# A change to a kernel

A Trainium2 kernel in raw Bass. Each change is traced through the code before it is run; then its result is given, and at the end why.

## The inputs

The reference program's inputs, by name, type and shape:

~~~text
L0_attn_x: float32 [2, 1024, 256]
L0_attn_slope_rate: float32 [16, 1, 1]
L0_attn_W_qkvu: float32 [1024, 256]
L0_attn_W_out: float32 [256, 256]
L0_ffn_wg: float32 [8, 256]
L0_ffn_sh_gate: float32 [512, 256]
L0_ffn_sh_up: float32 [512, 256]
L0_ffn_sh_down: float32 [256, 512]
L0_ffn_ex_gate: float32 [8, 512, 256]
L0_ffn_ex_up: float32 [8, 512, 256]
L0_ffn_ex_down: float32 [8, 256, 512]
L0_c: float32 [2, 256]
L0_wmod: float32 [256, 1536]
~~~

## The kernel

This version passes the check below. Parts that the changes do not touch are left out, as marked.

~~~python
import numpy as np
from contextlib import ExitStack
import concourse.bass as bass
from concourse import mybir
P = 128
B, S, D = 2, 1024, 256
KD = D // P
NH, DH = 16, 16
HP = P // DH
NT = B * S // P
NC = S // P
NE, FF, NSH = 8, 512, 8
KF = FF // P
TOP = 2
PIECE = KD * FF
NPIECE = 3
SLOT = 2 * NPIECE * PIECE
SHARED_AT = NE * SLOT + 4 * NH * P
NG = TOP * NT + NE - 1
ROW = 2 * D + 4
ACC = B * S + P
LN_EPS, RMS_EPS = 1e-5, 1e-6
GT = 4
XPOOL = 3
RT_PICKED, RT_DONE = 17, 35
def build(nc, t):
    f32, bf16, i32, u32 = mybir.dt.float32, mybir.dt.bfloat16, mybir.dt.int32, mybir.dt.uint32
    ALU, ACT, AX = mybir.AluOpType, mybir.ActivationFunctionType, mybir.AxisListType
    ctx = ExitStack()
    with ctx:
        def sb(name, shape, dt=f32):
            return ctx.enter_context(nc.sbuf_tensor(name, shape, dt))
        def sem(name):
            return ctx.enter_context(nc.semaphore(name))
# ... lines 35 to 37 left out
        def in_att(n):
            at[0] += n
            return att[:, at[0] - n:at[0]]
# ... lines 41 to 45 left out
        wqkvu = in_att(KD * 4 * D).rearrange("p (k n) -> p k n", k=KD)
        sp = in_att(NH * P).bitcast(bf16).rearrange("p (a j h n) -> p a j h n", a=2, j=4, h=4)
        utok = in_att(2 * D).rearrange("p (a n) -> p a n", a=2)
        vp = in_att(2 * D).bitcast(bf16).rearrange("p (a b n) -> p a b n", a=2, b=2)
        xres = sb("xres", [P, NT, D])
        h2s = sb("h2s", [P, NT, ROW], bf16)
        w_parts = sb("w_hl", [P, KD * 4 * D])
        w_hl = w_parts[:].bitcast(bf16).rearrange("p (a k n) -> p a k n", a=2, k=KD)
# ... lines 54 to 56 left out
        def keep(name):
            return kept[:, kept_at[name]:kept_at[name] + KEPT_PARTS[name]]
# ... lines 59 to 76 left out
        mv2 = sb("mv2", [P, 2, 2])
        rs2 = sb("rs2", [P, 2, 6])
# ... lines 79 to 83 left out
        def carve(n, dt=f32):
            words = n if dt == f32 else n // 2
            used[0] += words
            return tmp[:, used[0] - words:used[0]] if dt == f32 else tmp[:, used[0] - words:used[0]].bitcast(dt)
        def two(n=D):
            return carve(2 * n).rearrange("p (a n) -> p a n", a=2)
        def two_t():
            return carve(2 * D).rearrange("p (a k n) -> p a k n", a=2, k=KD)
# ... lines 92 to 95 left out
        ytok, sq, yT, xn2, h2, h2T = two(), two(), two_t(), two(), two(), two_t()
# ... lines 97 to 99 left out
        sg = [carve(FF) for _ in range(2)]
# ... lines 101 to 106 left out
        sd = score[:, NH * P:2 * NH * P].rearrange("p (j h n) -> p j h n", j=4, h=4)
        def stage(x, q):
            if isinstance(x, int):
                at_ = (x + 1) * SLOT + 2 * q * PIECE
                return wx[:, at_:at_ + 2 * PIECE].bitcast(f32)
            return wx[:].bitcast(f32)[:, bass.ds((x + 1) * (SLOT // 2) + q * PIECE, PIECE)]
# ... lines 113 to 115 left out
        def route(n, dt=f32):
            rused[0] += n
            a = rt[:, rused[0] - n:rused[0]]
            return a if dt == f32 else a.bitcast(dt)
        def route3(dt=f32):
            return route(NT * NE, dt).rearrange("p (t e) -> p t e", t=NT)
        lm, ex, pr, eq, pick, m1, m2, pr2, pos = (route3() for _ in range(9))
# ... lines 123 to 136 left out
        onesb = sb("onesb", [P, P], bf16)
        jt = sb("jt", [1, NG])
        cbc = h2s[:].rearrange("p t d -> p (t d)").bitcast(f32)[:, KD * 6 * D:KD * (6 * D + B * P)].rearrange(
            "p (k b n) -> p k b n", k=KD, b=B)
        wout = h2s[:].rearrange("p t d -> p (t d)").bitcast(f32)[:, KD * (6 * D + B * P):KD * (7 * D + B * P)].rearrange(
            "p (k n) -> p k n", k=KD)
        ps = ctx.enter_context(nc.psum_tensor("ps", [P, 8, 512], f32))
        tabs = h2T.rearrange("p a k n -> p (a k n)")
        lag, causal, posn = tabs[:, 0:P], tabs[:, P:2 * P], tabs[:, 2 * P:3 * P + 1]
        early = sd.rearrange("p j h n -> p (j h n)").rearrange("p (a b c n) -> p a b c n", a=2, b=B, c=2)
        sgn, mag = early[:, 0], early[:, 1]
        def half(bank, at, n=P):
            return ps[:, bank, at:at + n]
        names = ("w c0 c mod z0 z1 lz v0 a0 v1 a1 v2 p2 v3 mc mr vm va st mv sdv rs nm xn tp he "
                 "qkp kh qkr qe ue "
                 "wo wqh wql hl qf ql qs vp vr vb vl kp kd qd yt yte sh slo s sdm sg oe u umm kvv in_ sq y a r0 r x1 bs mv2 sd2 rc2 nm2 xn2 ha h h2 hi lo "
                 "tb hte lg le out cc ccb ge "
                 "cva cvd cvp fill ws wh wl rt rex rp sc1 sc2 mt2 "
                 "xt xe g u2 sl hh hi2 lo2 ht he2 yd ye acc gw gy meta0").split()
        s = {n: sem("s_" + n) for n in names}
        s_xg = [sem(f"s_xg{i}") for i in range(2)]
        s_x = [sem(f"s_xin{g}") for g in range(NT // GT)]
        s_st = [sem(f"s_st{i}") for i in range(2)]
        s_ld = [sem(f"s_ld{q}") for q in range(NPIECE)]
        s_qb = [sem(f"s_qb{i}") for i in range(2)]
        TURN_BANKS = (0, 1, 6, 7)
        PASSES = ((0, 0), (0, 1), (1, 0))
        block = ctx.enter_context(nc.Block())
        def late(c, b, k):
            c, b = c - (k + 1 - b) // 2, (b + k) % 2
            if isinstance(c, int) and not (0 <= c < NC):
                return None
            return 2 * c + b, c + NC * b, b
        def steps(eng, step, ahead=(), peel=NC):
            for c in range(3):
                for b in range(2):
# ... lines 173 to 177 left out
                for b in range(2):
                    step(c, b)
            for i, (c, b) in enumerate(((NC, 0), (NC, 1), (NC + 1, 0))):
                if ahead and ahead[i]:
                    ahead[i]()
                step(c, b)
        def wait(eng, name, value):
            if not isinstance(value, int) or value > 0:
                eng.wait_ge(s[name] if isinstance(name, str) else name, value)
        def loop(eng, count, body):
            body(0)
            with eng.Fori(1, count) as i:
                body(i)
        def cols(tile):
            return bass.ts(tile, P)
        NF = NT + NG
        LO, MID, HI = 6, NT - 2, NT + 6
        LAST = HI + (NF - HI - 2) // 2 * 2
        def attention_over(e):
            e.wait_ge(s["le"], NT)
            e.wait_ge(s["lo"], NT)
            e.wait_ge(s["kvv"], KD * NT)
        def pipeline(eng, step, between=None, begin=-1):
            for f in range(-1, LO):
                if f >= begin:
                    step(f, f % 2)
                if between:
                    between(f)
            with eng.Fori(LO, MID, 2) as f:
                for j in range(2):
                    step(f + j, j, False)
# ... lines 209 to 215 left out
        def tile_at(f, k, p, routed):
            if isinstance(f, int):
                g = f - k
                return (g, g % 2, g >= NT) if 0 <= g < NF else None
            return f - k, (p - k) % 2, routed
        def late_rows(f):
            return isinstance(f, int) and f == NT - 1
        def inner_free(e, g, routed):
            if routed and not (isinstance(g, int) and g < NT + 2):
                wait(e, "ht", g - NT - 1)
            else:
                wait(e, "yd", g - 1)
        def place(g, p):
            c = (g - p) // 2
            return c + NC * p
        def weights(part, low):
            return low * NPIECE * PIECE + part * PIECE
        @block.sync
        def _(e):
            xin = t["x"].rearrange("(t p) d -> p t d", p=P)
            for g in range(NT // GT):
                e.dma_start(xres[:, GT * g:GT * (g + 1), :], xin[:, GT * g:GT * (g + 1), :]).then_inc(s_x[g], 16)
            e.dma_start(wmod[:], t["wmod"]).then_inc(s["mod"], 16)
            e.dma_start(wqkvu, t["wqkvu"]).then_inc(s["w"], 16)
            e.dma_start(wout, t["wout"]).then_inc(s["wo"], 16)
            for q in range(NPIECE):
                e.dma_start(early_stage[:, q * PIECE:(q + 1) * PIECE], t["wexp"][NSH, :, q, :]).then_inc(s["ws"], 16)
            e.wait_ge(s["ws"], 16 * NPIECE)
            e.wait_ge(s["z0"], 2)
            zeros = qbd[0].rearrange("p k h a n -> p (k h a n)").bitcast(u32)
# ... lines 246 to 254 left out
            def step(c, b):
# ... lines 256 to 259 left out
                if isinstance(c, int) and n == 0:
                    e.wait_ge(s["ql"], 2 * KD * B)
                    e.wait_ge(s["z0"], 2)
                if isinstance(c, int) and n == 2:
                    e.wait_ge(s["ql"], 2 * KD * NT // GT)
                wait(e, "s", 4 * n - 4)
                for h in range(HP):
                    rows = slice(h * DH, (h + 1) * DH)
                    e.dma_start(qbd[b][rows, :, h].rearrange("p k a n -> p k (a n)"),
                                q_hl[rows, :, bass.ds(tile, 1)].rearrange("p k t a n -> p k (t a n)")).then_inc(s_qb[b], 16)
            steps(e, step)
            def load_expert(x):
                for q in range(NPIECE):
                    if x:
                        e.wait_ge(s_ld[q], 16 * x)
                    e.dma_start(stage(x, q), t["wexp"][x, :, q, :]).then_inc(s_ld[q], 16)
            def load_rows(g, p, routed):
                if routed:
# ... lines 278 to 282 left out
                    e.dma_start(xg[p].bitcast(u32).unsqueeze(1),
                                t["xg"].rearrange("(j p) d -> p j d", p=P)[:, bass.ds(row, 1), :]).then_inc(s_xg[p], 16)
                else:
                    if isinstance(g, int) and g < 2:
                        e.wait_ge(s["lo"], g + 1)
                        e.wait_ge(s["tp"], NT)
                    wait(e, "xe", g - 1)
                    e.dma_start(xg[p][:, 0:2 * D].unsqueeze(1), h2s[:, bass.ds(place(g, p), 1), 0:2 * D]).then_inc(s_xg[p], 16)
            def store_shared(g, p):
                wait(e, "ye", g + 1)
                e.dma_start(t["acc"][0:B * S, :].rearrange("(t p) d -> p t d", p=P)[:, bass.ds(place(g, p), 1), :],
                            yb[p].unsqueeze(1)).then_inc(s_st[p], 16)
            load_rows(0, 0, False)
            load_rows(1, 1, False)
            e.wait_ge(s["vp"], NT)
            e.wait_ge(s["qd"], NT)
            e.wait_ge(s["y"], NT)
            e.wait_ge(s["sg"], 4 * NT)
            load_expert(0)
            load_expert(1)
            e.wait_ge(s["lo"], NT)
            for x in range(NE):
                for g in range(2 * x + 2, 2 * x + 4):
# ... lines 306 to 330 left out
        def _(e):
# ... lines 332 to 334 left out
            for k in range(KD):
                e.wait_ge(s["wqh"], k + 1)
                e.tensor_tensor(w_hl[:, 1, k], wqkvu[:, k], w_hl[:, 0, k], ALU.subtract).then_inc(s["wql"], 1)
            for q in range(NPIECE):
                e.wait_ge(s["wh"], q + 1)
                at_ = SHARED_AT
                e.tensor_tensor(wx[:, at_ + weights(q, 1):at_ + weights(q, 1) + PIECE],
                                early_stage[:, q * PIECE:(q + 1) * PIECE],
                                wx[:, at_ + weights(q, 0):at_ + weights(q, 0) + PIECE], ALU.subtract).then_inc(s["wl"], 1)
            def prepare(n, tile, p):
                if isinstance(n, int) and n == 2:
                    e.wait_ge(s["ql"], 2 * KD * NT // GT)
                wait(e, "in_", n - 1)
                parts = q_hl[:, :, bass.ds(tile, 1)]
                e.tensor_tensor(qdec[:, p].unsqueeze(2), parts[:, :, :, 0], parts[:, :, :, 1], ALU.add).then_inc(s["qs"], 1)
                wait(e, "qs", n + 1)
                e.tensor_tensor(qdec[:, p], qdec[:, p], dq[:, :, :], ALU.mult).then_inc(s["qd"], 1)
            def step(c, b):
                nx, me, pp = (late(c, b, k) for k in (-1, 0, 3))
                if me is not None:
                    n, tile, p = me
                    wait(e, "vr", 3 * n + 2)
                    wait(e, "sg", 4 * n - 4)
                    e.tensor_tensor(vp[:, p, 1], vtok[:, p, :], vp[:, p, 0], ALU.subtract).then_inc(s["vl"], 1)
                if pp is not None:
                    w, tile, p = pp
                    wait(e, "xn2", w + 1)
                    e.tensor_tensor(xn2[:, p], xn2[:, p], modr[:, p, 2], ALU.mult).then_inc(s["ha"], 1)
                    wait(e, "ha", w + 1)
                    wait(e, "tb", w - 1)
                    wait(e, "hi", w - 1)
                    e.tensor_tensor(h2[:, p], xn2[:, p], modr[:, p, 1], ALU.add).then_inc(s["h2"], 1)
                if nx is not None:
                    prepare(*nx)
                if pp is not None:
                    wait(e, "hi", w + 1)
                    wait(e, "h2", w + 1)
                    e.tensor_tensor(h2s[:, bass.ds(tile, 1), D:2 * D], h2[:, p:p + 1, :],
                                    h2s[:, bass.ds(tile, 1), 0:D], ALU.subtract).then_inc(s["lo"], 1)
            e.wait_ge(s["ql"], 2 * KD * B)
            e.wait_ge(s["p2"], 1)
            prepare(0, 0, 0)
            steps(e, step, peel=NC - 1)
            attention_over(e)
            e.memset(dst_i[:], 0)
            def split_low(x):
                q = NPIECE - 1
                e.wait_ge(s["cva"], NPIECE * (x + 1))
                wait(e, "cvp", x)
                at_ = x * SLOT
                e.tensor_tensor(wx[:, at_ + weights(q, 1):at_ + weights(q, 1) + PIECE], stage(x, q),
                                wx[:, at_ + weights(q, 0):at_ + weights(q, 0) + PIECE], ALU.subtract).then_inc(s["cvp"], 1)
            def dispatch(which, tiles):
                for n in tiles:
                    e.indirect_dma_start(t["xg"], bass.IndirectOffsetOnAxis(ap=(idx1, idx2)[which][:, n:n + 1], axis=0),
                                         h2s[:, n, :].bitcast(u32), None).then_inc(s[("sc1", "sc2")[which]], 16)
# ... lines 391 to 400 left out
            for g in range(NG):
                e.wait_ge(s["meta0"], g + 1)
                e.wait_ge(s["ye"], NT + g + 1)
                if g:
                    e.wait_ge(s["acc"], 16 * g)
                e.indirect_dma_start(t["acc"], bass.IndirectOffsetOnAxis(ap=dst_i[:, g:g + 1], axis=0),
                                     yb[g % 2], None, compute_op=ALU.add).then_inc(s["acc"], 16)
        @block.scalar
        def _(e):
            e.dma_start(cT[:], t["cT"]).then_inc(s["c0"], 16)
            e.dma_start(kept[:], t["kept"]).then_inc(s["c"], 16)
            e.dma_start(tabs[:, 0:3 * P + 1], t["decay_tables"]).then_inc(s["c"], 16)
            e.dma_start(jt[:], t["jt"]).then_inc(s["cc"], 16)
            e.wait_ge(s["c0"], 16)
            e.activation(cs[:], cT[:], ACT.Silu).then_inc(s["a0"], 1)
            e.wait_ge(s["mv"], NT)
            e.activation(rs1[:, 0, :], mv1[:, :, 1], ACT.Sqrt, bias=epst[:, 0:1]).then_inc(s["sdv"], 1)
            e.wait_ge(s["w"], 16)
            for k in range(KD):
                e.activation(w_hl[:, 0, k], wqkvu[:, k], ACT.Copy).then_inc(s["wqh"], 1)
            e.wait_ge(s["mc"], 1)
            for i in range(NT // GT):
                b, g = i % B, i // B + NT // GT // B * (i % B)
                e.wait_ge(s["tp"], GT * (i + 1))
                for k in range(KD):
                    wait(e, "hl", KD * (i - B) + k + 1 if i >= B else 0)
                    for dst in (whole[:, 2 * b + k], h_hl[:, 0, k, g * GT * P:(g + 1) * GT * P]):
                        e.activation(dst, ps[:, TURN_BANKS[2 * b + k], :], ACT.Identity,
                                     scale=modc[:, 1, k, b:b + 1], bias=modc[:, 0, k, b:b + 1]).then_inc(s["he"], 1)
                if 0 < i <= NPIECE:
                    at_, q = SHARED_AT, i - 1
                    e.wait_ge(s["ws"], 16 * NPIECE)
                    e.activation(wx[:, at_ + weights(q, 0):at_ + weights(q, 0) + PIECE],
                                 early_stage[:, q * PIECE:(q + 1) * PIECE], ACT.Copy).then_inc(s["wh"], 1)
            e.wait_ge(s["v0"], 6)
            e.wait_ge(s["v1"], 2)
            for h in range(NH):
                e.activation(decay[:, h, :], lag[:, :], ACT.Exp, scale=nsl[:, h:h + 1]).then_inc(s["a1"], 1)
            for k in range(KD):
                e.activation(dq[:, k, :], posn[:, 0:P], ACT.Exp, scale=nsl[:, NH + k:NH + k + 1])
                e.activation(bdec[:, k:k + 1], posn[:, P - 1:P], ACT.Exp, scale=nsl[:, NH + k:NH + k + 1]).then_inc(s["a1"], 1)
            e.activation(dk[:, :, :], slr.unsqueeze(2).to_broadcast([P, NH, DH]), ACT.Exp,
                         scale=npos[:, 0:1]).then_inc(s["p2"], 1)
            e.wait_ge(s["wl"], NPIECE)
            def queries_keys(i):
                for b in range(B):
                    g = i + NT // GT // B * b
                    for j in range(2 * KD):
# ... lines 449 to 451 left out
                        if isinstance(done, int) and not done:
                            e.wait_ge(s["hl"], KD * NT // GT)
                        else:
                            e.wait_ge(s["ql"], 2 * KD * done - 2 * KD + j + 1)
                        e.activation(whole[:, j], src, ACT.Silu).then_inc(s["qf"], 1)
                        if j < KD:
                            e.activation(q_hl[:, j, bass.ts(g, GT), 0], src.rearrange("p (t n) -> p t n", t=GT), ACT.Silu).then_inc(s["qe"], 1)
# ... lines 459 to 462 left out
            def step_attention(c, b):
                me, va, pr, pp = (late(c, b, k) for k in range(4))
                def high(j):
                    if me is not None:
                        wait(e, "sdm", 4 * n + j + 1)
                        wait(e, "sg", 4 * n + j - 3)
                        e.activation(sp[:, 0, j], sd[:, j], ACT.Copy).then_inc(s["sh"], 1)
                if me is not None:
                    n, tile, p = me
                    wait(e, "vp", n + 1)
                    wait(e, "sg", 4 * n - 4)
                    wait(e, "u", n - 1)
                    e.activation(vtok[:, p, :], half(0, 0, D), ACT.Copy).then_inc(s["vr"], 1)
                    e.activation(vp[:, p, 0], half(0, 0, D), ACT.Copy).then_inc(s["vr"], 1)
                    wait(e, "y", n - 1)
                    e.activation(utok[:, p], half(0, D, D), ACT.Copy).then_inc(s["vr"], 1)
                if pr is not None:
                    m, _, q = pr
                    wait(e, "yt", m + 1)
                    wait(e, "a", m - 1)
                    e.activation(yT[:, q], half(7, D, D).rearrange("p (k n) -> p k n", k=KD), ACT.Copy).then_inc(s["yte"], 1)
                high(0)
                if pr is not None:
                    wait(e, "sq", m + 1)
                    e.activation(rs2[:, q, 0:1], rs2[:, q, 5:6], ACT.Sqrt, scale=1.0 / D, bias=epst[:, 1:2]).then_inc(s["r0"], 1)
                if pp is not None:
                    w, place_w, r = pp
                    wait(e, "h2", w + 1)
                    e.activation(h2s[:, bass.ds(place_w, 1), 0:D], h2[:, r:r + 1, :], ACT.Copy).then_inc(s["hi"], 1)
                high(1)
                if pp is not None:
                    wait(e, "tb", w + 1)
                    wait(e, "lg", w - 1)
                    e.activation(h2T[:, r], half(4, 0, D).rearrange("p (k n) -> p k n", k=KD), ACT.Copy).then_inc(s["hte"], 1)
                high(2)
                if pr is not None:
                    wait(e, "mv2", m + 1)
                    e.activation(rs2[:, q, 2:3], mv2[:, q, 1:2], ACT.Sqrt, bias=epst[:, 0:1]).then_inc(s["sd2"], 1)
                if va is not None:
                    v, _, q = va
                    wait(e, "y", v + 1)
                    wait(e, "r0", v - 1)
                    e.activation(sq[:, q], half(5, 0, D), ACT.Square, accum_out=rs2[:, q, 5:6]).then_inc(s["sq"], 1)
                high(3)
                if pp is not None:
                    wait(e, "lg", w + 1)
                    e.activation(logit[:, bass.ds(place_w, 1), :], half(4, D, NE).unsqueeze(1), ACT.Copy).then_inc(s["le"], 1)
            def split_high(x, q):
                wait(e, "cvd", NPIECE * x)
                e.wait_ge(s_ld[q], 16 * x + 16)
                e.activation(wx[:, bass.ds(x * SLOT + weights(q, 0), PIECE)], stage(x, q), ACT.Copy).then_inc(s["cva"], 1)
            def step(f, p, routed=None):
                if (y := tile_at(f, 2, p, routed)) and y[2]:
                    g, q, _ = y
                    wait(e, "ht", g - NT + 1)
                    if not isinstance(g, int) or g >= NT + 2:
                        wait(e, "yd", g - 1)
                    e.activation(hsT[q], ps[:, 5, :].bitcast(bf16), ACT.Copy).then_inc(s["he2"], 1)
                if (y := tile_at(f, 2, p, routed)) and y[2]:
                    g, q, _ = y
# ... lines 523 to 525 left out
                    e.activation(gbw[q].unsqueeze(1), modr[:, 0, 3:4, :], ACT.Copy,
                                 scale=wrow[:, 0, bass.ds(g - NT, 1)]).then_inc(s["gw"], 1)
                if (y := tile_at(f, 0, p, routed)):
                    g, q, _ = y
                    shared = not y[2]
                    wait(e, "g", g + 1)
                    wait(e, "hh", g - 1)
                    e.activation(sg[q], ps[:, 1 + 2 * q, :], ACT.Silu).then_inc(s["sl"], 1)
                    if shared and q == 1:
                        split_high((g - 1) // 2, 2)
# ... lines 536 to 539 left out
                    if isinstance(g, int) and g == 0:
                        e.wait_ge(s["a"], NT)
                    e.activation(hs[q][:, 0:FF], hf[q], ACT.Copy).then_inc(s["hi2"], 1)
                    if shared and q == 0 and not (isinstance(g, int) and g == 0):
                        split_high(g // 2, 1)
            def first_inner():
                e.wait_ge(s["u"], NT)
                e.wait_ge(s["in_"], NT)
                step(0, 0)
            def extra(f):
                if f == -1:
                    e.wait_ge(s["rt"], 2)
                    e.activation(ex, lm, ACT.Exp).then_inc(s["rex"], 1)
                if f == 0:
                    split_high(0, 0)
                    split_high(0, 1)
# ... lines 556 to 558 left out
        def _(e):
            e.memset(epst[:, 0:1], LN_EPS).then_inc(s["v1"], 1)
            e.memset(epst[:, 1:2], RMS_EPS).then_inc(s["v1"], 1)
            for g in range(NT // GT):
                e.wait_ge(s_x[g], 16)
                for i in range(GT * g, GT * (g + 1)):
                    e.bn_stats(st1[:, i, :], xres[:, i, :]).then_inc(s["st"], 1)
            e.wait_ge(s["st"], NT)
            for i in range(NT):
# ... lines 568 to 574 left out
            def split_inputs(i):
                b, g = i % B, i // B + NT // GT // B * (i % B)
                for k in range(KD):
                    e.wait_ge(s["he"], 2 * (KD * i + k + 1))
                    part = slice(g * GT * P, (g + 1) * GT * P)
                    e.tensor_tensor(h_hl[:, 1, k, part], whole[:, 2 * b + k], h_hl[:, 0, k, part], ALU.subtract).then_inc(s["hl"], 1)
            def normalise(i):
                for b in range(B):
                    if i:
                        split_inputs(b)
                    for j in range(GT):
                        n = GT * (B * i + b) + j
                        tile = GT * (i + NT // GT // B * b) + j
                        wait(e, "tp", n - 3)
                        e.tensor_scalar(xn[:, j:j + 1, :], xres[:, bass.ds(tile, 1), :], rs1[:, 1, bass.ds(tile, 1)],
                                        rs1[:, 2, bass.ds(tile, 1)], ALU.mult, ALU.add).then_inc(s["xn"], 1)
            normalise(0)
            e.wait_ge(s["c"], 32)
# ... lines 593 to 602 left out
            e.tensor_copy(modc[:, 0], pm[:, 0])
            e.tensor_scalar(modc[:, 1], pm[:, 1], 1.0, None, ALU.add).then_inc(s["mc"], 1)
            normalise(1)
            split_inputs(2)
            split_inputs(3)
            e.wait_ge(s["mr"], 2)
            for b in range(B):
                src = ps[:, 2 + 2 * b:4 + 2 * b, :].rearrange("p a (c n) -> p (a c) n", c=2)
                e.tensor_copy(modr[:, b, 1:2, :], src[:, 1:2])
                e.tensor_scalar(modr[:, b, 2:3, :], src[:, 2:3], 1.0, None, ALU.add).then_inc(s["vm"], 1)
                for j in (0, 3):
                    e.tensor_scalar(sgn[:, b, j // 3, :], src[:, j], 0.0, 2.0, ALU.is_ge, ALU.mult).then_inc(s["va"], 1)
                    e.wait_ge(s["va"], 2 * b + j // 3 + 1)
                    e.scalar_tensor_tensor(out=mag[:, b, j // 3, :], in0=sgn[:, b, j // 3, :], scalar=-1.0,
                                           in1=src[:, j], op0=ALU.add, op1=ALU.mult).then_inc(s["vb"], 1)
            e.wait_ge(s["vb"], 2 * B)
            e.tensor_scalar(mag, mag, 0.25, None, ALU.max).then_inc(s["vb"], 1)
            e.wait_ge(s["vb"], 2 * B + 1)
            for b in range(B):
                for j in (0, 3):
                    e.scalar_tensor_tensor(out=modr[:, b, j, :], in0=sgn[:, b, j // 3, :], scalar=-1.0,
                                           in1=mag[:, b, j // 3, :], op0=ALU.add, op1=ALU.mult).then_inc(s["vm"], 1)
            e.wait_ge(s["vm"], 3 * B)
            e.wait_ge(s["wo"], 16)
            for b in range(B):
                e.tensor_tensor(woutg[:, b], wout, modr[:, b, 0:1, :].to_broadcast([P, KD, D]), ALU.mult).then_inc(s["v3"], 1)
            e.wait_ge(s["a1"], NH)
            e.tensor_tensor(decay, decay, causal[:, :].unsqueeze(1).to_broadcast([P, NH, P]), ALU.mult).then_inc(s["lz"], 1)
            with e.Fori(0, NT // GT // B) as i:
                for b in range(B):
                    g = i + NT // GT // B * b
                    for j in range(2 * KD):
                        e.wait_ge(s["qe"], 2 * KD * (B * i + b) + j + 1)
                        e.wait_ge(s["qf"], 2 * KD * (B * i + b) + j + 1)
                        if j < KD:
                            parts = q_hl[:, j, bass.ts(g, GT)]
                            e.tensor_tensor(parts[:, :, 1], whole[:, j].rearrange("p (t n) -> p t n", t=GT),
                                            parts[:, :, 0], ALU.subtract).then_inc(s["ql"], 1)
                        else:
                            e.tensor_tensor(k_hl[:, 1, j - KD, bass.ts(g, GT * P)], whole[:, j],
                                            k_hl[:, 0, j - KD, bass.ts(g, GT * P)], ALU.subtract).then_inc(s["ql"], 1)
            e.wait_ge(s["lz"], 1)
            e.wait_ge(s["p2"], 1)
            e.wait_ge(s["z1"], 1)
            def scores(n, j):
                wait(e, "s", 4 * n + j + 1)
                wait(e, "slo", 4 * n + j - 3)
                e.tensor_tensor(sd[:, j], ps[:, 2 + j % 2, :].rearrange("p (h n) -> p h n", h=4),
                                decay[:, 4 * j:4 * j + 4, :], ALU.mult).then_inc(s["sdm"], 1)
            def low(n, j):
                wait(e, "sh", 4 * n + j + 1)
                e.tensor_tensor(sp[:, 1, j], sd[:, j], sp[:, 0, j], ALU.subtract).then_inc(s["slo"], 1)
            def step_attention(c, b):
                me, va, pr = late(c, b, 0), late(c, b, 1), late(c, b, 2)
                if pr is not None:
                    m, mt, q = pr
                if va is not None:
                    v, _, r = va
                    wait(e, "u", v + 1)
                    e.tensor_tensor(um, half(6, 0, D).rearrange("p (k n) -> p k n", k=KD), headm[:], ALU.mult).then_inc(s["umm"], 1)
                if me is not None:
                    n, tile, p = me
                    wait(e, "kp", n + 1)
                    wait(e, "u", n - 1)
                    e.tensor_tensor(kdec[:, p, :], half(1, 0, D), dk[:].rearrange("p h d -> p (h d)"), ALU.mult).then_inc(s["kd"], 1)
                if va is not None:
                    wait(e, "umm", v + 1)
                    wait(e, "in_", v + 1)
                    for k in range(KD):
                        e.scalar_tensor_tensor(out=kv[:, r, k, :], in0=kv[:, r, k, :], scalar=bdec[:, k:k + 1],
                                               in1=um[:, k, :], op0=ALU.mult, op1=ALU.add).then_inc(s["kvv"], 1)
                if me is not None:
                    scores(n, 0)
                    scores(n, 1)
                    low(n, 0)
                if pr is not None:
                    wait(e, "r0", m + 1)
                    e.reciprocal(rs2[:, q, 1:2], rs2[:, q, 0:1]).then_inc(s["r"], 1)
                    wait(e, "r", m + 1)
                    wait(e, "a", m + 1)
                    e.scalar_tensor_tensor(out=xres[:, bass.ds(mt, 1), :], in0=half(7, 0, D).unsqueeze(1), scalar=rs2[:, q, 1:2],
                                           in1=xres[:, bass.ds(mt, 1), :], op0=ALU.mult, op1=ALU.add).then_inc(s["x1"], 1)
                    wait(e, "x1", m + 1)
                if me is not None:
                    low(n, 1)
                    scores(n, 2)
                if pr is not None:
                    e.bn_stats(st2[:, q, :], xres[:, bass.ds(mt, 1), :]).then_inc(s["bs"], 1)
                    wait(e, "bs", m + 1)
                    wait(e, "nm2", m - 1)
                if me is not None:
                    low(n, 2)
                if pr is not None:
                    e.bn_aggr(mv2[:, q, :], st2[:, q, :]).then_inc(s["mv2"], 1)
                if va is not None:
                    wait(e, "sg", 4 * v + 4)
                    wait(e, "vr", 3 * v + 3)
                    wait(e, "yt", v - 1)
                    e.tensor_tensor(ytok[:, r], half(5, 0, D), utok[:, r], ALU.mult).then_inc(s["y"], 1)
                if me is not None:
                    scores(n, 3)
                if pr is not None:
                    wait(e, "sd2", m + 1)
                    e.reciprocal(rs2[:, q, 3:4], rs2[:, q, 2:3]).then_inc(s["rc2"], 1)
                    wait(e, "rc2", m + 1)
                    e.scalar_tensor_tensor(out=rs2[:, q, 4:5], in0=mv2[:, q, 0:1], scalar=-1.0, in1=rs2[:, q, 3:4],
                                           op0=ALU.mult, op1=ALU.mult).then_inc(s["nm2"], 1)
                    wait(e, "nm2", m + 1)
                    wait(e, "h2", m - 1)
                    e.tensor_scalar(xn2[:, q:q + 1, :], xres[:, bass.ds(mt, 1), :], rs2[:, q, 3:4], rs2[:, q, 4:5],
                                    ALU.mult, ALU.add).then_inc(s["xn2"], 1)
                if me is not None:
                    low(n, 3)
            count = [0]
            def link(ins):
                ins.then_inc(s["rt"], 1)
                count[0] += 1
                e.wait_ge(s["rt"], count[0])
            def over(a):
                return a.unsqueeze(2).to_broadcast([P, NT, NE])
            def routing():
                revb = rev[:, :].unsqueeze(1).to_broadcast([P, NT, NE])
                yield link(e.tensor_reduce(mx, logit[:], AX.X, ALU.max))
                yield link(e.tensor_tensor(lm, logit[:], over(mx), ALU.subtract))
                e.wait_ge(s["rex"], 1)
                yield link(e.tensor_reduce(sm, ex, AX.X, ALU.add))
                yield link(e.reciprocal(rsm, sm))
                yield link(e.tensor_tensor(pr, ex, over(rsm), ALU.mult))
                def first_largest(probs, largest, mark, onehot):
                    yield link(e.tensor_reduce(largest, probs, AX.X, ALU.max))
                    yield link(e.tensor_tensor(eq, probs, over(largest), ALU.is_equal))
                    yield link(e.tensor_tensor(pick, eq, revb, ALU.mult))
                    yield link(e.tensor_reduce(mark, pick, AX.X, ALU.max))
                    yield link(e.tensor_tensor(onehot, revb, over(mark), ALU.is_equal))
# ... lines 737 to 768 left out
            def split_low(x, q):
                wait(e, "cvd", NPIECE * x)
                e.wait_ge(s["cva"], NPIECE * x + q + 1)
                if q == 1:
                    wait(e, "cvp", min(x, XPOOL) if isinstance(x, int) else XPOOL)
                e.tensor_tensor(wx[:, bass.ds(x * SLOT + weights(q, 1), PIECE)], stage(x, q),
                                wx[:, bass.ds(x * SLOT + weights(q, 0), PIECE)], ALU.subtract).then_inc(
                                    s["cvd"], 2 if q == 1 and isinstance(x, int) and x < XPOOL else 1)
            def take_rows(f, p, routed):
# ... lines 778 to 782 left out
                if (y := tile_at(f, -1, p, routed)) and y[2]:
# ... lines 784 to 792 left out
                    e.scalar_tensor_tensor(out=dst_i[:, j], in0=m[:, 1:2], scalar=-1.0, in1=zer[:, 0:1],
                                           op0=ALU.add, op1=ALU.add).then_inc(s["meta0"], 1)
            def step(f, p, routed=None):
                if not late_rows(f):
                    take_rows(f, p, routed)
                if (y := tile_at(f, 1, p, routed)):
                    g, q, _ = y
                    wait(e, "hi2", g + 1)
                    e.tensor_tensor(hs[q][:, FF:2 * FF], hf[q], hs[q][:, 0:FF], ALU.subtract).then_inc(s["lo2"], 1)
                if (y := tile_at(f, 0, p, routed)):
                    g, q, _ = y
# ... lines 804 to 807 left out
                    wait(e, "sl", g + 1)
                    e.tensor_tensor(hf[q], ps[:, 2 + 2 * q, :], sg[q], ALU.mult).then_inc(s["hh"], 1)
                    if shared and q == 0 and not (isinstance(g, int) and g == 0):
                        split_low(g // 2, 0)
                    if shared and q == 1 and not (isinstance(g, int) and g < 2 * XPOOL):
                        split_low((g - 1) // 2, 2)
                if (y := tile_at(f, 3, p, routed)):
                    g, q, _ = y
                    if y[2]:
                        r = g - NT
                        wait(e, "gw", r + 1)
                        e.scalar_tensor_tensor(out=gbw[q].unsqueeze(1), in0=modr[:, 1, 3:4, :], scalar=wrow[:, 1, bass.ds(r, 1)],
                                               in1=gbw[q].unsqueeze(1), op0=ALU.mult, op1=ALU.add).then_inc(s["gy"], 1)
                        wait(e, "yd", g + 1)
                        wait(e, "gy", g + 1)
# ... lines 823 to 827 left out
                    else:
                        wait(e, s_st[q], 8 * (g - q))
                        wait(e, "yd", g + 1)
                        if isinstance(g, int) and g == 0:
                            e.wait_ge(s["h2"], NT)
                        e.tensor_tensor(yb[q], ps[:, 6 + q, 0:D], modr[:, q, 3, :], ALU.mult).then_inc(s["gy"], 1)
                        wait(e, "gy", g + 1)
                        e.tensor_tensor(yb[q].unsqueeze(1), yb[q].unsqueeze(1), xres[:, bass.ds(place(g, q), 1), :],
                                        ALU.add).then_inc(s["ye"], 1)
                if late_rows(f):
                    take_rows(f, p, routed)
            def first_rows():
                e.wait_ge(s["u"], NT)
                step(-1, 1)
            def first_inner():
                e.wait_ge(s["in_"], NT)
                e.wait_ge(s["kvv"], KD * NT)
                step(0, 0)
            steps(e, step_attention, (first_rows, None, first_inner))
# ... lines 847 to 850 left out
            def extra(f):
                for _ in range(share[f]):
                    next(todo, None)
                if f == 0:
                    split_low(0, 0)
# ... lines 856 to 858 left out
        def _(e):
            def turn(i):
                for b in range(B):
                    for j in range(GT):
                        n = GT * (B * i + b) + j
                        e.wait_ge(s["xn"], n + 1)
                        if j == 0:
                            wait(e, "he", 2 * KD * (B * i + b - 1))
                        for k in range(KD):
                            ins = e.transpose(half(TURN_BANKS[2 * b + k], j * P), xn[:, j, k * P:(k + 1) * P], ident[:])
                        ins.then_inc(s["tp"], 1)
# ... lines 870 to 887 left out
            ins.then_inc(s["mr"], 1)
            e.wait_ge(s["wql"], KD)
            def project(i):
                for b in range(B):
                    g = i + NT // GT // B * b
                    for j in range(2 * KD):
# ... lines 894 to 898 left out
                        if isinstance(done, int) and j == 0:
                            e.wait_ge(s["hl"], KD * (done + 1))
                        for n in range(3 * KD):
                            kk, (a, w) = n // 3, PASSES[n % 3]
# ... lines 903 to 905 left out
            project(0)
            e.wait_ge(s["hl"], KD * NT // GT)
            with e.Fori(1, NT // GT // B) as i:
                project(i)
            e.wait_ge(s["qe"], 2 * KD * NT // GT - 2)
            e.wait_ge(s["ql"], 2 * KD * B)
            e.wait_ge(s["v3"], B)
            def qk(n, tile, p, j):
                wait(e, "sdm", 4 * n + j - 1)
                if j == 0:
                    wait(e, s_qb[p], 16 * HP * (tile - NC * p + 1))
                k = j // 2
                for i, (a, w) in enumerate(PASSES):
                    ins = e.matmul(ps[:, 2 + j % 2, :].rearrange("p (h n) -> p h n", h=4), k_hl[:, w, k, cols(tile)],
                                   qbd[p][:, k, 4 * (j % 2):4 * (j % 2) + 4, a, :], start=i == 0, stop=i == 2)
                ins.then_inc(s["s"], 1)
            def inter(n, p):
                wait(e, "sq", n)
                wait(e, "y", n)
                wait(e, "qd", n + 1)
                wait(e, "kvv", KD * (n - 1))
                wait(e, "vl", n + 1)
                for k in range(KD):
                    ins = e.matmul(half(5, k * P), qdec[:, p, k, :], kv[:, p, k, :], start=k == 0, stop=False,
                                   skip_group_check=True)
                ins.then_inc(s["in_"], 1)
            def values(n, p, j):
                wait(e, "slo", 4 * n + j + 1)
                for h in range(4 * j, 4 * j + 4):
                    for i, (a, v) in enumerate(PASSES):
                        ins = e.matmul(half(5, h * DH, DH), sp[:, a, j, h % 4, :], vp[:, p, v, h * DH:(h + 1) * DH],
                                       start=False, stop=i == 2, skip_group_check=True)
                ins.then_inc(s["sg"], 1)
            def step_attention(c, b):
                me, va, pr, pp = (late(c, b, k) for k in range(4))
                if me is not None:
                    n, tile, p = me
                    wait(e, "vr", 3 * n)
                    if isinstance(c, int) and n == 2:
                        e.wait_ge(s["ql"], 2 * KD * NT // GT)
                    for i in range(3 * KD):
                        k, (a, w) = i // 3, PASSES[i % 3]
                        ins = e.matmul(ps[:, 0, :], h_hl[:, a, k, cols(tile)], w_hl[:, w, k, 2 * D:4 * D],
                                       start=i == 0, stop=i == 3 * KD - 1)
                    ins.then_inc(s["vp"], 1)
                    wait(e, "kd", n)
                    for k in range(KD):
                        for a in range(2):
                            ins = e.matmul(half(1, k * P), k_hl[:, a, k, cols(tile)], identb[:], start=a == 0, stop=a == 1)
                    ins.then_inc(s["kp"], 1)
                if va is not None:
                    v, _, r = va
                    inter(v, r)
                for j in range(4):
                    if va is not None:
                        values(v, r, j)
                    if me is not None:
                        qk(n, tile, p, j)
                    if j == 0 and pr is not None:
                        m, _, q = pr
                        wait(e, "y", m + 1)
                        wait(e, "x1", m)
                        for k in range(KD):
                            ins = e.transpose(half(7, D + k * P), ytok[:, q, k * P:(k + 1) * P], ident[:])
                        ins.then_inc(s["yt"], 1)
                    if j == 1 and pr is not None:
                        wait(e, "yte", m + 1)
                        for k in range(KD):
                            ins = e.matmul(half(7, 0, D), yT[:, q, k, :], woutg[:, q, k, :], start=k == 0, stop=k == KD - 1)
                        ins.then_inc(s["a"], 1)
                    if j == 2 and pp is not None:
                        w, _, r2 = pp
                        wait(e, "h2", w + 1)
                        wait(e, "le", w)
                        for k in range(KD):
                            ins = e.transpose(half(4, k * P), h2[:, r2, k * P:(k + 1) * P], ident[:])
                        ins.then_inc(s["tb"], 1)
                if me is not None:
                    wait(e, "kd", n + 1)
                    wait(e, "umm", n)
                    wait(e, "vr", 3 * n + 1)
                    if isinstance(c, int) and n == 0:
                        e.wait_ge(s["qe"], 2 * KD * NT // GT)
                    for k in range(KD):
                        ins = e.matmul(half(6, k * P), kdec[:, p, k * P:(k + 1) * P], vtok[:, p, k * P:(k + 1) * P],
                                       start=True, stop=True)
                    ins.then_inc(s["u"], 1)
                if pp is not None:
                    wait(e, "hte", w + 1)
                    for k in range(KD):
                        ins = e.matmul(half(4, D), h2T[:, r2, k, :], wg[:, k, :], start=k == 0, stop=k == KD - 1)
                    ins.then_inc(s["lg"], 1)
            def turn_rows(g, p, routed):
                wait(e, s_xg[p], 8 * (g - p) + 16)
                wait(e, "xe", g)
                for m in range(4):
                    ins = e.transpose(ps[:, 0, 0:D].bitcast(bf16)[:, m * P:(m + 1) * P], xg[p][:, m * P:(m + 1) * P], identb[:])
                ins.then_inc(s["xt"], 1)
            def slot(g, routed):
                if not routed:
                    return SHARED_AT
                return e.value_load(slot_of[0:1, bass.ds(g - NT, 1)], min_val=0, max_val=(NE - 1) * SLOT)
# ... lines 1008 to 1030 left out
            def turn_inner(g, p):
                wait(e, "lo2", g + 1)
                wait(e, "he2", g - NT)
                for m in range(2 * KF):
                    ins = e.transpose(ps[:, 5, :].bitcast(bf16)[:, m * P:(m + 1) * P], hs[p][:, m * P:(m + 1) * P], identb[:])
                ins.then_inc(s["ht"], 1)
# ... lines 1037 to 1067 left out
            def rank(f):
                if f != 1:
                    return
                e.wait_ge(s["rt"], RT_PICKED)
                e.matmul(half(5, 0, NT * NE), ustrict[:], picked, start=True, stop=False, skip_group_check=True)
                for k in range(1, NT):
                    e.matmul(half(5, k * NE, (NT - k) * NE), onesb[:], picked[:, 0:(NT - k) * NE],
                             start=False, stop=False, skip_group_check=True)
                for k in range(NT):
                    ins = e.matmul(half(5, NT * NE, NE), onesb[:], picked[:, k * NE:(k + 1) * NE],
                                   start=False, stop=k == NT - 1, skip_group_check=True)
                ins.then_inc(s["rp"], 1)
            def first_rows():
                e.wait_ge(s["vr"], 3 * NT)
                step(-1, 1)
            def first_gate_up():
                e.wait_ge(s["kd"], NT)
                e.wait_ge(s["sdm"], 4 * NT)
                step(0, 0)
# ... lines 1087 to 1090 left out
KEPT_PARTS = dict(ident=P, ones=P, slr=NH, slc=KD, headm=KD * P, wg=KD * P, rev=NE, tok1=NT, dummy=1)
KEPT = sum(KEPT_PARTS.values())
def constants():
# ... lines 1094 to 1096 left out
    return dict(
        lag=np.maximum(m[None, :] - m[:, None], 0).astype(f),
        causal=(m[None, :] >= m[:, None]).astype(f),
        posn=np.concatenate([np.tile(m + 1, (P, 1)), (P - 1 - m)[:, None]], 1).astype(f),
# ... lines 1101 to 1103 left out
        rev=np.tile(NE - np.arange(NE), (P, 1)).astype(f),
# ... lines 1105 to 1109 left out
    def rows(w):
        return np.ascontiguousarray(w.reshape(-1, P, w.shape[-1]).transpose(1, 0, 2))
# ... lines 1112 to 1118 left out
        wqkvu=rows(i["L0_attn_W_qkvu"].T),
# ... lines 1120 to 1133 left out
def kernel(**inputs):
# ... lines 1135 to 1138 left out
    t = {n: nc.dram_tensor("in_" + n, a.shape, mybir.dt.from_np(a.dtype), kind="ExternalInput").ap()
         for n, a in arrays.items()}
    t["xg"] = nc.dram_tensor("dispatched", [NG * P, ROW // 2], mybir.dt.uint32).ap()
    t["acc"] = nc.dram_tensor("expert_sum", [ACC, D], mybir.dt.float32).ap()
    t["out"] = nc.dram_tensor("out", [B * S, D], mybir.dt.float32, kind="ExternalOutput").ap()
# ... lines 1144 to 1147 left out
~~~

## The check

Each version is built for the chip and then run in the instruction-level simulator with its race detector on. The run must end, and the outputs must be finite and agree with the reference within bounds. A version can fail by a data race, a semaphore race, a deadlock, NaN or inf, wrong values, a read of memory that it has not written, or a refusal by the build. The simulator fills memory that was never written with NaN and refuses most reads of bytes that still belong to an earlier tile. The race detector takes semaphore waits and drains, with what follows from them, as order. Queue order serves between TensorE's matmuls and transposes, except in the row-tile case below; on another engine it does not order a compute instruction's write after an earlier compute instruction's read, whatever the distance. It also counts as data races, when nothing orders them, two engines on one PSUM bank and 32-partition quadrant, reads included; two matmuls from different row tiles of one tiling mode into one bank and quadrant; and two Pool instructions in which different Q7 cores both read or both write the same 16 partitions, the cores being counted from each operand's start partition. A wait on an engine's compute instruction covers its earlier compute instructions. Most reads of SBUF or PSUM bytes last written under another tensor's name are refused, padding included.

## Change 1, to the kernel above

~~~diff
--- before.py
+++ after.py
@@ -149,7 +149,7 @@
             return ps[:, bank, at:at + n]
         names = ("w c0 c mod z0 z1 lz v0 a0 v1 a1 v2 p2 v3 mc mr vm va st mv sdv rs nm xn tp he "
                  "qkp kh qkr qe ue "
-                 "wo wqh wql hl qf ql qs vp vr vb vl kp kd qd yt yte sh slo s sdm sg oe u umm kvv in_ sq y a r0 r x1 bs mv2 sd2 rc2 nm2 xn2 ha h h2 hi lo "
+                 "wo wqh wql hl qf ql qs vp vr vb vl kp kd qd yt yte sh slo slp s sdm sg oe u umm kvv in_ sq y a r0 r x1 bs mv2 sd2 rc2 nm2 xn2 ha h h2 hi lo "
                  "tb hte lg le out cc ccb ge "
                  "cva cvd cvp fill ws wh wl rt rex rp sc1 sc2 mt2 "
                  "xt xe g u2 sl hh hi2 lo2 ht he2 yd ye acc gw gy meta0").split()
@@ -190,6 +190,14 @@
                 body(i)
         def cols(tile):
             return bass.ts(tile, P)
+        def low(eng, n, j):
+            wait(eng, "sh", 4 * n + j + 1)
+            eng.tensor_tensor(sp[:, 1, j], sd[:, j], sp[:, 0, j], ALU.subtract).then_inc(s["slp" if j == 1 else "slo"], 1)
+        def lows_done(eng, n, j):
+            if j == 1:
+                wait(eng, "slp", n + 1)
+            else:
+                wait(eng, "slo", 3 * n + (1, None, 2, 3)[j])
         NF = NT + NG
         LO, MID, HI = 6, NT - 2, NT + 6
         LAST = HI + (NF - HI - 2) // 2 * 2
@@ -356,6 +364,7 @@
                     wait(e, "vr", 3 * n + 2)
                     wait(e, "sg", 4 * n - 4)
                     e.tensor_tensor(vp[:, p, 1], vtok[:, p, :], vp[:, p, 0], ALU.subtract).then_inc(s["vl"], 1)
+                    low(e, n, 1)
                 if pp is not None:
                     w, tile, p = pp
                     wait(e, "xn2", w + 1)
@@ -415,9 +424,6 @@
             e.activation(cs[:], cT[:], ACT.Silu).then_inc(s["a0"], 1)
             e.wait_ge(s["mv"], NT)
             e.activation(rs1[:, 0, :], mv1[:, :, 1], ACT.Sqrt, bias=epst[:, 0:1]).then_inc(s["sdv"], 1)
-            e.wait_ge(s["w"], 16)
-            for k in range(KD):
-                e.activation(w_hl[:, 0, k], wqkvu[:, k], ACT.Copy).then_inc(s["wqh"], 1)
             e.wait_ge(s["mc"], 1)
             for i in range(NT // GT):
                 b, g = i % B, i // B + NT // GT // B * (i % B)
@@ -427,8 +433,11 @@
                     for dst in (whole[:, 2 * b + k], h_hl[:, 0, k, g * GT * P:(g + 1) * GT * P]):
                         e.activation(dst, ps[:, TURN_BANKS[2 * b + k], :], ACT.Identity,
                                      scale=modc[:, 1, k, b:b + 1], bias=modc[:, 0, k, b:b + 1]).then_inc(s["he"], 1)
-                if 0 < i <= NPIECE:
-                    at_, q = SHARED_AT, i - 1
+                if i < KD:
+                    e.wait_ge(s["w"], 16)
+                    e.activation(w_hl[:, 0, i], wqkvu[:, i], ACT.Copy).then_inc(s["wqh"], 1)
+                for q in ((), (), (0,), (1, 2))[i]:
+                    at_ = SHARED_AT
                     e.wait_ge(s["ws"], 16 * NPIECE)
                     e.activation(wx[:, at_ + weights(q, 0):at_ + weights(q, 0) + PIECE],
                                  early_stage[:, q * PIECE:(q + 1) * PIECE], ACT.Copy).then_inc(s["wh"], 1)
@@ -504,6 +513,11 @@
                     wait(e, "r0", v - 1)
                     e.activation(sq[:, q], half(5, 0, D), ACT.Square, accum_out=rs2[:, q, 5:6]).then_inc(s["sq"], 1)
                 high(3)
+                if pr is not None:
+                    wait(e, "nm2", m + 1)
+                    wait(e, "h2", m - 1)
+                    e.activation(xn2[:, pr[2]:pr[2] + 1, :], xres[:, bass.ds(pr[1], 1), :], ACT.Identity,
+                                 scale=rs2[:, pr[2], 3:4], bias=rs2[:, pr[2], 4:5]).then_inc(s["xn2"], 1)
                 if pp is not None:
                     wait(e, "lg", w + 1)
                     e.activation(logit[:, bass.ds(place_w, 1), :], half(4, D, NE).unsqueeze(1), ACT.Copy).then_inc(s["le"], 1)
@@ -646,12 +660,10 @@
             e.wait_ge(s["z1"], 1)
             def scores(n, j):
                 wait(e, "s", 4 * n + j + 1)
-                wait(e, "slo", 4 * n + j - 3)
+                if not isinstance(n, int) or n:
+                    lows_done(e, n - 1, j)
                 e.tensor_tensor(sd[:, j], ps[:, 2 + j % 2, :].rearrange("p (h n) -> p h n", h=4),
                                 decay[:, 4 * j:4 * j + 4, :], ALU.mult).then_inc(s["sdm"], 1)
-            def low(n, j):
-                wait(e, "sh", 4 * n + j + 1)
-                e.tensor_tensor(sp[:, 1, j], sd[:, j], sp[:, 0, j], ALU.subtract).then_inc(s["slo"], 1)
             def step_attention(c, b):
                 me, va, pr = late(c, b, 0), late(c, b, 1), late(c, b, 2)
                 if pr is not None:
@@ -674,7 +686,7 @@
                 if me is not None:
                     scores(n, 0)
                     scores(n, 1)
-                    low(n, 0)
+                    low(e, n, 0)
                 if pr is not None:
                     wait(e, "r0", m + 1)
                     e.reciprocal(rs2[:, q, 1:2], rs2[:, q, 0:1]).then_inc(s["r"], 1)
@@ -684,14 +696,13 @@
                                            in1=xres[:, bass.ds(mt, 1), :], op0=ALU.mult, op1=ALU.add).then_inc(s["x1"], 1)
                     wait(e, "x1", m + 1)
                 if me is not None:
-                    low(n, 1)
                     scores(n, 2)
                 if pr is not None:
                     e.bn_stats(st2[:, q, :], xres[:, bass.ds(mt, 1), :]).then_inc(s["bs"], 1)
                     wait(e, "bs", m + 1)
                     wait(e, "nm2", m - 1)
                 if me is not None:
-                    low(n, 2)
+                    low(e, n, 2)
                 if pr is not None:
                     e.bn_aggr(mv2[:, q, :], st2[:, q, :]).then_inc(s["mv2"], 1)
                 if va is not None:
@@ -707,12 +718,8 @@
                     wait(e, "rc2", m + 1)
                     e.scalar_tensor_tensor(out=rs2[:, q, 4:5], in0=mv2[:, q, 0:1], scalar=-1.0, in1=rs2[:, q, 3:4],
                                            op0=ALU.mult, op1=ALU.mult).then_inc(s["nm2"], 1)
-                    wait(e, "nm2", m + 1)
-                    wait(e, "h2", m - 1)
-                    e.tensor_scalar(xn2[:, q:q + 1, :], xres[:, bass.ds(mt, 1), :], rs2[:, q, 3:4], rs2[:, q, 4:5],
-                                    ALU.mult, ALU.add).then_inc(s["xn2"], 1)
                 if me is not None:
-                    low(n, 3)
+                    low(e, n, 3)
             count = [0]
             def link(ins):
                 ins.then_inc(s["rt"], 1)
@@ -930,7 +937,7 @@
                                    skip_group_check=True)
                 ins.then_inc(s["in_"], 1)
             def values(n, p, j):
-                wait(e, "slo", 4 * n + j + 1)
+                lows_done(e, n, j)
                 for h in range(4 * j, 4 * j + 4):
                     for i, (a, v) in enumerate(PASSES):
                         ins = e.matmul(half(5, h * DH, DH), sp[:, a, j, h % 4, :], vp[:, p, v, h * DH:(h + 1) * DH],
~~~

### Trace

1. The hunks, in order.
 - `names`: one new semaphore, `slp`.
 - Shared helpers: `low(eng, n, j)` increments `slp` for j == 1 and `slo` otherwise. `lows_done` waits `slp >= n+1`, or `slo >= 3n + 1, 2, 3` for j = 0, 2, 3.
 - Pool step: `low(e, n, 1)` is added after the `vl` subtract and before the `pp` block. It reads `sd[:, 1]` and `sp[:, 0, 1]` and writes `sp[:, 1, 1]`.
 - Activation prologue: the two `w_hl` copies (`wqh`) move into the `he` loop at i = 0, 1. The `wh` copies move from i = 1, 2, 3 to i = 2 (q 0) and i = 3 (q 1, 2).
 - Activation step: the `xn2` normalisation is added after `high(3)`.
 - Vector: `scores` waits through `lows_done(n - 1, j)`; the local `low`, the call `low(n, 1)` and the `xn2` tensor_scalar with its two waits are removed.
 - Tensor: `values` waits through `lows_done`.

2. Semaphore counts. Per n, Vector increments `slo` for j = 0, 2, 3. For n = 0 the values are 1, 2, 3 and for n = 5 they are 16, 17, 18, matching `3 * n + (1, None, 2, 3)[j]`. Pool increments `slp` once per n. After n = 15 the totals are 48 and 16. Each semaphore has one incrementing engine among the printed lines, so the renumbering is consistent.

3. Is `sd[:, 1]` safe to overwrite in `scores(n, 1)`? It waits `slp >= n`, so Pool's read for n-1 is done. That Pool instruction waited for `sh`, so the Activation read is done too. For `sp[:, 1, 1]`, `high(1)` waits `sg >= 4n - 2`, the n-1 `values` for j = 1, and Pool's write follows `sh >= 4n + 2`. These hazards are covered by waits.

4. Operands of the new Pool instruction: `sd`, `sp[:, 0]` and `sp[:, 1]` are all SBUF on 128 partitions. The Trainium skill (PSUM page) forbids GpSimd any PSUM access, and none is made here.

5. Moved prologue copies. Can Pool's `wqh` wait or Tensor's `wql` wait close a circle with the `he` loop? Activation at i = 0 needs `mc` and `tp >= 4`, then copies `w_hl` after `w >= 16`. Tensor's `wql` wait stands after the `mr` increment. At i = 2 the Activation waits `hl >= 1`, which Vector produces in `split_inputs(0)` from `he` of i = 0. The printed lines show no circle. The tuple has four entries and NT // GT = 4. `wh` still rises 1, 2, 3 for q = 0, 1, 2, which suits Pool's `wait_ge(s["wh"], q + 1)`.

6. The `xn2` move. Activation waits `nm2 >= m+1`, which covers the Vector writes of `rs2[:, q, 3:4]` and `4:5`, and `x1` before them. `h2 >= m-1` covers Pool's read of the same `xn2` half for m-2. When Vector later rewrites `rs2[:, q, 3:4]` for m+2 it waits `sd2 >= m+3`; that Activation instruction comes after the `xn2` of m, and a wait covers earlier instructions. The operands are SBUF and `[P, 1]` scalars, so the move itself has its order.

7. Does Pool's new wait fit Activation's order within a step? Pool's order in `step(c, b)` is now: `vl`, then `low(e, n, 1)` with wait `sh >= 4n + 2`, then the `pp` block with `xn2` multiply and the add that increments `h2`, then `prepare`, then `lo`.
 Activation's order in `step_attention(c, b)` is: three `vr` copies, `yte`, `high(0)`, `r0`, then for `pp` `wait(e, "h2", w + 1)` and the `hi` copy, then `high(1)`. `sh` reaches 4n + 2 only at `high(1)`.
 Both engines take `pp = late(c, b, 3)` with the same formula, so w is the same tile.

8. By hand, first trips.
 - (0,0), n = 0: `late(0,0,3)` gives c = -2, so None. Activation runs `high(0)`, `high(1)`; `sh` reaches 2 and Pool's `low(0,1)` proceeds.
 - (0,1), n = 1: c = 0 - 3//2 = -1, None. Pool waits `sh >= 6`, which arrives.
 - (1,0), n = 2: c = 1 - 4//2 = -1, None. Pool waits `sh >= 10`, which arrives.
 - (1,1), n = 3: c = 1 - 3//2 = 0, b = 0, so w = 0. Pool waits `sh >= 14` at `low(e, 3, 1)`. Activation passes `high(0)`, so `sh` is 13, then waits `h2 >= 1` before the `hi` copy. The first `h2` increment is Pool's add for w = 0, which stands after `low(e, 3, 1)` in the same call.

9. Can anything break this circle? The printed increments of `h2` are only on Pool's `e.tensor_tensor(h2[:, p], ...)`. The printed increments of `sh` are only in `high`. The Trainium skill (PSUM page) describes the ScalarE and GpSimdE queues as strict FIFO, so neither engine gets past its blocked instruction to the one the other needs. Before the change, j = 1 was subtracted on Vector, and Pool reached `h2` with no `sh` wait in front of it.

10. Could the left-out lines of `steps` reorder the calls? They may only alter how the loops call `step`; the order within the one call for n = 3, w = 0 is printed in full for both engines. Neither `h2` for w = 0 nor `high(1)` for n = 3 has another call site. A middle step such as (4,1), n = 9, w = 6 holds the same circle, but the run does not get there. At the tail `me` is None, so the last trips would not block.

11. Weighing. The counts, the buffer reuse and the `xn2` move are ordered. The Pool–Activation circle is met at n = 3 on every schedule: Pool holds `h2` behind `sh >= 14`, and Activation holds `sh` 14 behind `h2 >= 1`. The other engines then starve behind these two. The forecast is a deadlock in the fourth attention step.

Verdict before the run: it deadlocks (chance of passing: 2 in 100).

### Result

The version deadlocked.

~~~text
DeadlockException: Deadlock detected!
simulate(): machine quiescent with 47 timeline(s) still parked — deadlock:
  core 0 I-119: parked on SemWait { wait: SyncWait { sync_type: semaphore, id: 150, ant_name: Some("s_s"), wait_mode: sem_ge_imm, wait_value: Some(16), wait_reg: None }, receive_overhead_ns: 0 }
  core 0 I-1282: parked on SemWait { wait: SyncWait { sync_type: semaphore, id: 172, ant_name: Some("s_h2"), wait_mode: sem_ge_imm, wait_value: Some(1), wait_reg: None }, receive_overhead_ns: 8 }
  core 0 I-2343: parked on SemWait { wait: SyncWait { sync_type: semaphore, id: 147, ant_name: Some("s_sh"), wait_mode: sem_ge_imm, wait_value: Some(15), wait_reg: None }, receive_overhead_ns: 7 }
  core 0 I-3827: parked on SemWait { wait: SyncWait { sync_type: semaphore, id: 172, ant_name: Some("s_h2"), wait_mode: sem_ge_imm, wait_value: Some(1), wait_reg: None }, receive_overhead_ns: 29 }
[cut]
~~~

## Trying a fix

Steps 8 and 9 found this circle. `s_h2` >= 1 is the wait for w = 0 of the `hi` copy and of Tensor's `tb`; `s_sh` >= 15 is Vector's `low(e, 3, 2)`; `s_s` >= 16 is Sync at n = 5. Pool's `sh` >= 14 is likely in the cut part.

~~~diff
--- before.py
+++ after.py
@@ -365,5 +365,4 @@
                     wait(e, "sg", 4 * n - 4)
                     e.tensor_tensor(vp[:, p, 1], vtok[:, p, :], vp[:, p, 0], ALU.subtract).then_inc(s["vl"], 1)
-                    low(e, n, 1)
                 if pp is not None:
                     w, tile, p = pp
@@ -374,4 +373,6 @@
                     wait(e, "hi", w - 1)
                     e.tensor_tensor(h2[:, p], xn2[:, p], modr[:, p, 1], ALU.add).then_inc(s["h2"], 1)
+                if me is not None:
+                    low(e, n, 1)
                 if nx is not None:
                     prepare(*nx)
~~~

Pool now issues the `h2` add before it waits for `sh` >= 4n + 2. That add needs `xn2` from the previous step and older `tb` and `hi`, and the `vl` subtract ahead of it needs `vr` copies that Activation makes before its `hi` copy, so Activation can pass its `hi` copy and reach `high(1)`. Counts and buffer waits stay as they were, and `prepare` is not needed in the same step. The remaining risk is a left-out wait that still uses the old `slo` total, or a hazard in the moved prologue copies; both seem unlikely. Chance of passing: 86 in 100.

The patched version passed the check.

The pass confirms that with `low(e, n, 1)` behind the `h2` add the run ends; the patched version was not run on a chip. The forecast guessed at left-out `slo` waits: none blocks this run. The moved prologue copies were not tested alone. The patch cures the circle and keeps every part of the change; it gives up only the subtract's early place, before the `h2` work. The end of Pool's step, after `lo`, would break the circle too, since `hi` precedes `high(1)`; that place was not run.

## Why change 1 failed

An engine that issues in order must not wait for a signal that can come only after a signal which that same engine gives behind the wait, whether the chain runs through one other engine or several. The rule comes from the order of the printed lines, with the strict FIFO queues that step 9 cites. Before the change Pool's step had no wait on `sh`, which kept `h2` free of `high(1)`. A chip would hang as well, since the Trainium skill's page on debugging hangs names unsatisfiable semaphore waits as a cause.

The trace in hindsight. Steps 8 and 9 decided it and hold: the first names the step in which each engine waits for the other, and the second shows that the printed code raises each of the two semaphores on only one engine.

The result bears out step 10's judgement that the omitted part of `steps` does not break the cycle; that step rested on the order inside one call, which is printed. The patched version retains the renumbered `slo`/`slp`, the moved prologue copies and the `xn2` move, so its pass agrees with what steps 2, 5 and 6 conclude, though no run tested them alone. Step 5 spoke only of printed lines. The trace named no second fault, and none showed.

To carry over. When work with a wait moves to another in-order engine, list what that engine must still signal behind the new wait, and check in each kind of step, the first and last trips included, whether the awaited engine needs one of those signals first, directly or through other engines.
